# Two graph layers: neighbour sums, then relational attention, each with normalisation

A Trainium2 kernel in raw Bass, and a series of changes to it. Each change is traced through the code, then its result is given.

The kernel sorts edges into steps of 128, each step tied to one tile of destination nodes, and computes a neighbour-sum layer followed by an attention layer over typed edges. In the attention phase the batches hold 16 steps. The Pool engine gathers source rows into four `rows` slots, the scalar and vector engines turn scores into segment-wise softmax weights, and the tensor engine sums weighted rows per step into PSUM, which the vector engine adds to `acc`. `in_batches` runs one body per batch on the scalar, vector and tensor engines and overlaps preparing batch `i + 1`, scoring batch `i` and summing batch `i - 1`. Everything is ordered by hand-counted semaphores, several of which start with standing counts so that the first waits pass. A last loop divides by the denominators, adds the residual `x1_back`, normalises each row and stores it.

## The inputs

The reference program's inputs, by name, type and shape:

~~~text
x: float32 [6250, 256]
src: int32 [106250]
dst: int32 [106250]
edge_type_8: int32 [106250]
L0_gnn_w0: float32 [256, 256]
L0_gnn_w1: float32 [256, 256]
L1_gnn_W: float32 [8, 256, 256]
L1_gnn_attn_src: float32 [8, 32]
L1_gnn_attn_dst: float32 [8, 32]
~~~

## The kernel

This version passes the check below. Parts that the changes do not touch are left out, as marked.

~~~python
from contextlib import ExitStack
import concourse.bass as bass
from concourse import mybir
P = 128
F32 = mybir.dt.float32
BF16 = mybir.dt.bfloat16
I32 = mybir.dt.int32
I16 = mybir.dt.int16
ALU = mybir.AluOpType
ACT = mybir.ActivationFunctionType
X = mybir.AxisListType.X
BIG = 1.0e30
NO_NODE = 8191.0
LN_EPS = 1e-5
DEN_EPS = 1e-12
SLOPE = 0.2
def graph_layers(nc, x, xT, src, dst, etype, w0, w1, W, WT, attn_src, attn_dst, out):
    N, D = x.shape
    E = src.shape[0]
    R = W.shape[0]
    H, HD = attn_src.shape
    DC = D // P
    NT = -(-N // P) + 1
    NP_ = NT * P
    ET = -(-E // P)
    TAIL = E - (ET - 1) * P
    B = P // H
    NB = -(-(ET + NT - 2) // B)
    STEPS = B * NB
    BLK = -(-STEPS // P)
    KP = BLK * P
    FULL = (ET - 1) // P
    REST = (ET - 1) - FULL * P
    RH = R * H
    AW = D + H
    NACC = 4
    KW = 2 * P + 2
    SLOTS = B + 1
    assert D == H * HD and B * H == P
    def dram(name, shape, dt):
        return nc.dram_tensor(name, shape, dt, kind="Internal").ap()
    edge_rows_d = dram("edge_rows_d", [KP, 4 * P], F32)
    step_rows_d = dram("step_rows_d", [KP, P], I16)
    step_tile_d = dram("step_tile_d", [KP], I32)
    sums_d = [dram(f"sums_d{u}", [NP_, D], F32) for u in range(NACC)]
    ha_d = dram("ha_d", [NP_, R * AW], F32)
    x1_d = dram("x1_d", [NP_, D], F32)
    kl_d = dram("kl_d", [KP * H, KW], F32)
    feat_d = dram("feat_d", [3, KP * P], BF16)
    last_d = dram("last_d", [1 + KP], F32)
    first_d = dram("first_d", [KP + 1], F32)
    with ExitStack() as ctx:
        def sb(name, shape, dt):
            return ctx.enter_context(nc.sbuf_tensor(name, shape, dt))
        def sem(name):
            return ctx.enter_context(nc.semaphore(name))
        HALF = DC * NP_
        nodes = sb("nodes", [P, NT * AW], F32)
        region = sb("region", [P, 2 * HALF], F32)
        ZW = 4864 + NT * RH
        edge_z = sb("edge_z", [P, ZW], F32)
        type_t = sb("type_t", [P, KP], F32)
        local_t = sb("local_t", [P, KP], F32)
        idx_t = sb("idx_t", [P, KP], I32)
        ident = sb("ident", [P, P], F32)
        iota_row = sb("iota_row", [P, P], F32)
        before = sb("before", [P, P], BF16)
        nfeat = sb("nfeat", [P, P], BF16)
        pick = sb("pick", [P, H * SLOTS], F32)
        ones = sb("ones", [P, 1], F32)
        part = sb("part", [P, 1], F32)
# ... lines 72 to 74 left out
        ps = ctx.enter_context(nc.psum_tensor("ps", [P, 8, 512], F32))
        assert D * NT <= HALF
        def view(base, at, *shape):
            n = 1
            for s in shape:
                n *= s
            v = base[:, at:at + n]
            names = "abcd"[:len(shape)]
            if len(shape) > 1:
                v = v.rearrange(f"p ({' '.join(names)}) -> p {' '.join(names)}",
                                **{k: s for k, s in zip(names, shape)})
            return v
        o = 0
        rows_i = view(nodes, o, 3, BLK, P).bitcast(I32); o += 3 * BLK * P
        rows_f = view(nodes, o, BLK, 4 * P); o += BLK * 4 * P
        step_f = view(nodes, o, BLK, 4 * P); o += BLK * 4 * P
        firsts = view(nodes, o, KP); o += KP
        cmp = view(nodes, o, KP); o += KP
        step_local = view(nodes, o, BLK, P); o += BLK * P
        assert o <= NT * D
        o = 0
        dm = view(nodes, o, BLK, P + 1); o += BLK * (P + 1)
        valid = view(nodes, o, BLK, P); o += BLK * P
        kl_rows = view(nodes, o, BLK, KW); o += BLK * KW
        feats = [view(nodes, o + BLK * P // 2 * a, BLK * P // 2).bitcast(BF16)
                 .rearrange("p (b e) -> p b e", b=BLK) for a in range(3)]; o += 3 * BLK * P // 2
        near = view(nodes, o, BLK, P); o += BLK * P
        assert o <= BLK * 7 * P
        square = view(nodes, BLK * 11 * P, BLK, P).bitcast(I32)
        digit = view(nodes, BLK * 12 * P, BLK, P).bitcast(I32)
        w_nat = view(region, HALF + NT * D - R * DC * D, R, DC, D)
        SPLIT = (NT - R * DC) // 2
        o = 2 * KP + 2 * DC * D
        step16 = view(edge_z, o, BLK * P // 2).bitcast(I16).rearrange("p (b e) -> p b e", b=BLK); o += BLK * P
        misc = view(edge_z, o, 512); o += 512
        xs0 = [view(edge_z, o + DC * P * h, DC, P) for h in range(2)]; o += 2 * DC * P
        assert o <= ZW
        NZ = 800
        ki = misc[:, 0:8].bitcast(I32)
        kt = misc[:, 8:16].bitcast(I32)
        kf = misc[:, 16:24]
        kh = misc[:, 24:32]
        jfi = misc[:, 32:40].bitcast(I32)
        cf = misc[:, 40:48]
        i_f = misc[:, 48:56]
        j_f = misc[:, 56:64]
# ... lines 121 to 129 left out
        blk = misc[:, 264:264 + DC * 2 * H].rearrange("p (c n) -> p c n", c=DC)
        tile_row = sb("tile_row", [1, KP], I32)
        wab = sb("wab", [P, DC, 2 * RH], F32)
        xT_sb = view(region, 0, DC, NP_)
        y_sb = view(region, HALF, NT * D)
        o = 0
        src_t = view(edge_z, o, KP); o += KP
        trash_t = view(edge_z, o, KP); o += KP
        w0_sb = view(edge_z, o, DC, D); o += DC * D
        w1_sb = view(edge_z, o, DC, D); o += DC * D
# ... lines 140 to 156 left out
        xts = [view(edge_z, 2 * DC * P * h, 2, DC, P) for h in range(2)]
        o = 2 * KP
        assert 4 * DC * P + 2 * D <= o
        xn = [view(edge_z, 4 * DC * P, 2, D), view(edge_z, o + DC * D, 2, D)]; o += 2 * DC * D
# ... lines 161 to 167 left out
        rstd = [sb(f"rstd{h}", [P, 2], F32) for h in range(2)]
        acc = view(nodes, 0, NT * AW)
        o = 0
        rows = [view(region, o + B * AW * s, B, AW) for s in range(4)]; o += 4 * B * AW
# ... lines 172 to 181 left out
        kl = [view(edge_z, o + KW * h, KW) for h in range(2)]; o += 2 * KW
        s_row = [view(edge_z, o + P * h, P) for h in range(2)]; o += 2 * P
        z_row = [view(edge_z, o + P * h, P) for h in range(2)]; o += 2 * P
        run = view(edge_z, o, P); o += P
        peak = view(edge_z, o, P); o += P
        led = view(edge_z, o, P); o += P
        e_row = view(edge_z, o, P); o += P
        lev = view(edge_z, o, 4, H, SLOTS); o += 4 * H * SLOTS
        lev_W, lev_A, lev_K, lev_H = [view(edge_z, o - (4 - n) * H * SLOTS, H * SLOTS) for n in range(4)]
        fore = view(edge_z, o, H, SLOTS); o += H * SLOTS
        back = view(edge_z, o, H * SLOTS + 1); o += H * SLOTS + 1
        picked = [view(edge_z, o + H * SLOTS * n, H * SLOTS) for n in range(2)]; o += 2 * H * SLOTS
        hm = view(edge_z, o, 1); o += 1
        inits = view(edge_z, o, 2); o += 2
# ... lines 196 to 205 left out
        names = """pads_set edges_in weights_in wx_in iotas setup rows_stored firsts_made step_rows steps_stored
# ... lines 207 to 210 left out
            xn_made xt_ps xts_made ab_ps ab_copied tabs_in h_made h_copied
            begun idx_ready mask_made st_ps st_made b_made prod_made bsel_made ac_made turned z_out sloped
            run_made hm_made lev_ps lev_in swept picked_made fore_made drop_made carry_kept peaked shifted
            factors fm_made fm_ps scaled exps w_turned w_ready aparts sel_made acc_zero pool_turns msgs segs added
            den_made rden_made res_made sum_made fstats_made fstats_seen faggr_made fveps_made frstd_made
            fin_made""".split()
        (pads_set, edges_in, weights_in, wx_in, iotas, setup, rows_stored, firsts_made, step_rows, steps_stored,
# ... lines 218 to 221 left out
         xn_made, xt_ps, xts_made, ab_ps, ab_copied, tabs_in, h_made, h_copied,
         begun, idx_ready, mask_made, st_ps, st_made, b_made, prod_made, bsel_made, ac_made, turned, z_out, sloped,
         run_made, hm_made, lev_ps, lev_in, swept, picked_made, fore_made, drop_made, carry_kept, peaked, shifted,
         factors, fm_made, fm_ps, scaled, exps, w_turned, w_ready, aparts, sel_made, acc_zero, pool_turns, msgs, segs, added,
         den_made, rden_made, res_made, sum_made, fstats_made, fstats_seen, faggr_made, fveps_made, frstd_made,
         fin_made) = [sem(n) for n in names]
        row_in = [sem(f"row_in{h}") for h in range(2)]
        x0_x = [sem(f"x0_x{h}") for h in range(2)]
        parts_in = [sem(f"parts_in{h}") for h in range(2)]
        x1_kept = [sem(f"x1_kept{h}") for h in range(2)]
        feat_in = [sem(f"feat_in{h}") for h in range(2)]
        kl_in = [sem(f"kl_in{h}") for h in range(2)]
        x1_in = [sem(f"x1_in{h}") for h in range(2)]
        stored = [sem(f"stored{h}") for h in range(2)]
        h_stored = [sem(f"h_stored{h}") for h in range(2)]
        scattered = [[sem(f"scattered{h}{u}") for u in range(4)] for h in range(2)]
        gath = [[sem(f"gath{s}{q}") for q in range(4)] for s in range(4)]
        block = ctx.enter_context(nc.Block())
        ds = bass.ds
        NQ = STEPS // 4
        ITN = NT // 2
        ITS = NB
        assert NT % 2 == 0 and NT < ITS
        SU = {}
        def rows_left(eng, h, times):
            if isinstance(times, int) and times <= 0:
                return
            for u in range(4):
                eng.wait_ge(scattered[h][u], 16 * times)
        def read_tiles(eng, at, n):
            regs = [eng.alloc_register(f"tile{k}_{nc.next_id()}") for k in range(n)]
            eng.load(regs, tile_row[0:1, ds(at, n)])
            return [eng.snap(r, min_val=0, max_val=NT - 1) for r in regs]
        def in_pairs(eng, first, end, body):
            with eng.Fori(0, (end - first) // 2) as i:
                for n in range(first, first + 2):
                    body(2 * i + n, n % 2, i + n // 2)
            if (end - first) % 2:
                body(end - 1, (end - 1) % 2, (end - 1) // 2)
        def ring(s, turn, by):
            return (s + by) % 4, turn + (s + by) // 4
        def is_batch(b):
            return not isinstance(b, int) or 0 <= b < NB
        def in_batches(eng, body):
            for i in range(-1, NB + 1):
                body(i, i % 4, i // 4)
        @block.vector
        def _(v):
            n = [0]
            n = [0]
            def do(ins):
                n[0] += 1
                ins.then_inc(setup, 1)
                v.wait_ge(setup, n[0])
            for a, pad in enumerate((int(NO_NODE), 0, 0)):
                v.memset(rows_i[:, a, FULL, :], pad).then_inc(pads_set, 1)
            v.memset(zeros, 0.0).then_inc(pads_set, 1)
            v.memset(xT_sb[:, :, N:NP_], 0.0).then_inc(pads_set, 1)
            v.memset(minus_half[:, :], -0.5).then_inc(pads_set, 1)
            v.wait_ge(iotas, 2)
            do(v.tensor_copy(iota_row[:, :], it_i))
            do(v.tensor_copy(part[:, :], pt_i))
            do(v.tensor_copy(iota8[:, :], it_i[:, 0:R]))
# ... lines 285 to 303 left out
            v.wait_ge(firsts_made, 1)
            do(v.tensor_copy(firsts, ps[:, 4:6, :].rearrange("p a n -> p (a n)")[:, 0:KP]))
            for b in range(BLK):
                do(v.tensor_scalar(cmp[:, 1:ET], firsts[:, 1:ET], kf[:, b:b + 1], None, ALU.is_le))
# ... lines 308 to 431 left out
            def whole_steps():
                v.wait_ge(firsts_io, 16 * 3)
                do(v.tensor_tensor(kl_rows[:, :, P + 1], kl_rows[:, :, KW - 1], kl_rows[:, :, P], ALU.mult))
                SU["kl"] = n[0]
                v.memset(nodes[:, N // P * D:NT * D], 0.0).then_inc(nodes_padded, 1)
            match_sources(0)
            edge_features()
# ... lines 439 to 456 left out
            def normalise(it, par, turns):
                v.wait_ge(rstd_made, it + 1)
                v.wait_ge(xt_ps, it + 1)
                v.wait_ge(x1_kept[par], 16 * (turns + 1))
                for h in range(2):
                    v.tensor_scalar(xn[par][:, h, :], tmp[par][:, h, :], moments[par][:, h, 0:1],
                                    rstd[par][:, h:h + 1], ALU.subtract, ALU.mult).then_inc(xn_made, 1)
# ... lines 464 to 521 left out
            def weigh(b, s, q):
                if q == 0:
                    v.wait_ge(w_ready, b + 1)
                v.tensor_tensor(rows[s][:, 4 * q:4 * q + 4, 0:D].rearrange("p u (h d) -> p u h d", h=H),
                                rows[s][:, 4 * q:4 * q + 4, 0:D].rearrange("p u (h d) -> p u h d", h=H),
                                rows[s][:, 4 * q:4 * q + 4, D:AW].unsqueeze(3).to_broadcast([P, 4, H, HD]),
                                ALU.mult).then_inc(msgs, 1)
            def add_sums(b, q, tile):
                for u in range(4):
                    at = B * b + 4 * q + u
                    v.wait_ge(segs, at + 65)
                    v.wait_ge(added, at + 4)
                    if q == 0 and u == 0:
                        v.wait_ge(scaled, 2 * b + 2)
                    v.tensor_tensor(acc[:, ds(tile[u] * AW, AW)], ps[:, u, 0:AW], acc[:, ds(tile[u] * AW, AW)],
                                    ALU.add).then_inc(added, 1)
            def rescale(b, tile):
                v.wait_ge(fm_ps, b + 1)
                v.wait_ge(added, B * b + 4)
                by = ps[:, 6, 4 * RH:4 * RH + H]
                sums_at = acc[:, ds(tile * AW, D)].rearrange("p (h d) -> p h d", h=H)
                den_at = acc[:, ds(tile * AW + D, H)]
                v.scalar_tensor_tensor(out=sums_at, in0=by.unsqueeze(2).to_broadcast([P, H, HD]), scalar=1.0,
                                       in1=sums_at, op0=ALU.add, op1=ALU.mult).then_inc(scaled, 1)
                v.scalar_tensor_tensor(out=den_at, in0=by, scalar=1.0, in1=den_at,
                                       op0=ALU.add, op1=ALU.mult).then_inc(scaled, 1)
            tile_regs = [v.alloc_register(f"sum_tile{k}") for k in range(B)]
            def batch(i, s, t):
# ... lines 550 to 564 left out
                if c:
                    v.wait_ge(z_out, i + 1)
                    v.scalar_tensor_tensor(out=s_row[h], in0=z_row[h], scalar=SLOPE, in1=z_row[h],
                                           op0=ALU.mult, op1=ALU.max).then_inc(sloped, 1)
                if a:
                    weigh(i - 1, was, 1)
                if c:
                    v.wait_ge(sloped, i + 1)
                    turn = (4 * t + s) // 2 if isinstance(t, int) else 2 * t + s // 2
                    v.wait_ge(kl_in[h], 16 * (turn + 1))
                    v.tensor_tensor_scan(run, kl[h][:, 0:P], s_row[h], 0.0, ALU.mult, ALU.max).then_inc(run_made, 1)
                    v.tensor_tensor_reduce(out=led, in0=kl[h][:, P + 2:KW], in1=s_row[h], scale=1.0, scalar=0.0,
                                           op0=ALU.mult, op1=ALU.max, accum_out=hm).then_inc(hm_made, 1)
                if p:
# ... lines 579 to 581 left out
                if c:
                    v.wait_ge(lev_in, i + 1)
                    v.wait_ge(carry_kept, i + 1)
                    v.tensor_tensor_scan(fore.rearrange("p h k -> p (h k)"), lev_W, lev_A, 0.0,
                                         ALU.mult, ALU.max).then_inc(swept, 1)
                    v.tensor_tensor_scan(back[:, 0:H * SLOTS][:, ::-1], lev_K[:, ::-1], lev_H[:, ::-1], 0.0,
                                         ALU.mult, ALU.max).then_inc(swept, 1)
                if a:
                    weigh(i - 1, was, 2)
                if c:
                    v.wait_ge(swept, 2 * i + 2)
                    for n, ends in enumerate((fore.rearrange("p h k -> p (h k)"), back[:, 1:H * SLOTS + 1])):
                        v.tensor_tensor_reduce(out=picked[n], in0=ends, in1=pick[:, :], scale=1.0, scalar=0.0,
                                               op0=ALU.mult, op1=ALU.add,
                                               accum_out=inits[:, n:n + 1]).then_inc(picked_made, 1)
                    carry = lev[:, 1, :, 0]
                    v.tensor_tensor(top, carry, back[:, 0:H * SLOTS].rearrange("p (h k) -> p h k", h=H)[:, :, 0],
                                    ALU.max).then_inc(drop_made, 1)
                if p:
                    prepare(i + 1, s + 1, 1)
                if a:
                    add_sums(i - 1, 1, tile[8:12])
                if c:
                    v.wait_ge(picked_made, 2 * i + 2)
                    v.tensor_tensor_scan(peak, kl[h][:, 0:P], s_row[h], inits[:, 0:1], ALU.mult,
                                         ALU.max).then_inc(fore_made, 1)
                    v.wait_ge(drop_made, 2 * i + 1)
                    v.tensor_tensor(drop, carry, top, ALU.subtract).then_inc(drop_made, 1)
                    v.wait_ge(fore_made, i + 1)
                    v.tensor_tensor_scan(peak[:, ::-1], kl[h][:, 1:P + 1][:, ::-1], peak[:, ::-1], inits[:, 1:2],
                                         ALU.mult, ALU.max).then_inc(peaked, 1)
                if a:
                    weigh(i - 1, was, 3)
                if c:
                    v.wait_ge(peaked, i + 3)
                    v.tensor_tensor(s_row[h], s_row[h], peak, ALU.subtract).then_inc(shifted, 1)
                    v.wait_ge(drop_made, 2 * i + 2)
                    v.tensor_copy(carry, fore[:, :, B]).then_inc(carry_kept, 1)
                if p:
                    prepare(i + 1, s + 1, 2)
                if a:
                    add_sums(i - 1, 2, tile[12:16])
                if p:
                    prepare(i + 1, s + 1, 3)
                if c:
                    v.wait_ge(factors, i + 1)
                    v.tensor_scalar(fm, factor, 1.0, ident[:, 0:1], ALU.subtract, ALU.mult).then_inc(fm_made, 1)
            in_batches(v, batch)
            add_sums(NB - 1, 3, read_tiles(v, STEPS - 4, 4))
            v.wait_ge(added, STEPS + 4)
            for h in range(2):
                v.sem_inc(stored[h], 16)
            v.sem_inc(fin_made, 4)
            def finish(it, par):
                v.wait_ge(frstd_made, it + 1)
                for h in range(2):
                    v.wait_ge(stored[h], 16 * (it + 1))
                    v.tensor_scalar(fin[h], res[par][:, h, :], moments[par][:, h, 0:1], rstd[par][:, h:h + 1],
                                    ALU.subtract, ALU.mult).then_inc(fin_made, 1)
            def residual_sums(it, par, turns):
                x2 = res[par]
                two = acc[:, ds(2 * it * AW, 2 * AW)].rearrange("p (t n) -> p t n", t=2)
                v.tensor_scalar(den[:, 0, :, :], two[:, :, D:AW], DEN_EPS, None, ALU.add).then_inc(den_made, 1)
                v.wait_ge(den_made, it + 1)
                v.reciprocal(den[:, 1, :, :], den[:, 0, :, :]).then_inc(rden_made, 1)
                v.wait_ge(rden_made, it + 1)
                v.wait_ge(fin_made, 2 * it + 2)
                v.tensor_tensor(x2.rearrange("p t (h d) -> p t h d", h=H),
                                two[:, :, 0:D].rearrange("p t (h d) -> p t h d", h=H),
                                den[:, 1, :, :].unsqueeze(3).to_broadcast([P, 2, H, HD]), ALU.mult).then_inc(res_made, 1)
                if not (isinstance(it, int) and it == 0):
                    finish(it - 1, 1 - par)
                v.wait_ge(res_made, it + 1)
                v.wait_ge(x1_in[par], 16 * (turns + 1))
                v.tensor_tensor(x2, x2, x1_back[par], ALU.add).then_inc(sum_made, 1)
                v.wait_ge(sum_made, it + 3)
                for h in range(2):
                    v.bn_stats(stats[h][:, :], x2[:, h, :]).then_inc(fstats_made, 1)
                for h in range(2):
                    v.wait_ge(fstats_made, 2 * it + h + 1)
                    v.sem_inc(fstats_seen, 1)
                    v.bn_aggr(moments[par][:, h, :], stats[h][:, :]).then_inc(faggr_made, 1)
                v.wait_ge(faggr_made, 2 * it + 2)
                v.tensor_scalar(veps[par][:, :], moments[par][:, :, 1], LN_EPS, None, ALU.add).then_inc(fveps_made, 1)
            residual_sums(0, 0, 0)
            in_pairs(v, 1, ITN, residual_sums)
            finish(ITN - 1, (ITN - 1) % 2)
        @block.sync
        def _(sp):
            sp.wait_ge(pads_set, 3)
            for a, arr in enumerate((dst, src, etype)):
                sp.dma_start(rows_i[:, a, 0:FULL, :],
                             arr[0:FULL * P * P].rearrange("(b p e) -> p b e", p=P, e=P)).then_inc(edges_in, 16)
                sp.dma_start(rows_i[0:REST, a, FULL, :],
# ... lines 676 to 688 left out
            def zero_sums(u):
                sp.dma_start(sums_d[u].rearrange("(p n) w -> p (n w)", p=P).rearrange("p (a n) -> p a n", n=NZ),
                             zeros.unsqueeze(1).to_broadcast([P, HALF // NZ, NZ])).then_inc(zeroed, 16)
# ... lines 692 to 704 left out
            def source_rows(it):
                for q in range(4):
                    sp.wait_ge(eq_used, 4 * it + q + 1)
                    sp.dma_start(row16[q % 2][:, :, :],
                                 step_rows_d[ds(16 * it + 4 * q, 4), :].partition_broadcast(P)).then_inc(row_in[q % 2], 16)
# ... lines 710 to 714 left out
            sp.dma_start(last_d[0:1].rearrange("(a n) -> a n", a=1), dm[0:1, 0, 0:1]).then_inc(lasts_io, 16)
            sp.dma_start(last_d[1:1 + KP].rearrange("(b p) -> p b", p=P), dm[:, :, P],
                         allow_slow_non_contiguous=True).then_inc(lasts_io, 16)
            sp.wait_ge(lasts_io, 32)
            sp.dma_start(dm[:, :, 0], last_d[0:KP].rearrange("(b p) -> p b", p=P),
                         allow_slow_non_contiguous=True).then_inc(lasts_io, 16)
            source_rows(2)
# ... lines 722 to 725 left out
            sp.wait_ge(setup, SU["firsts_kept"])
            sp.dma_start(first_d[KP:KP + 1].rearrange("(a n) -> a n", a=1), dm[0:1, 0, 0:1]).then_inc(firsts_io, 16)
            sp.dma_start(first_d[0:KP].rearrange("(b p) -> p b", p=P), kl_rows[:, :, 0],
                         allow_slow_non_contiguous=True).then_inc(firsts_io, 16)
            sp.wait_ge(firsts_io, 32)
            sp.dma_start(kl_rows[:, :, P], first_d[1:KP + 1].rearrange("(b p) -> p b", p=P),
                         allow_slow_non_contiguous=True).then_inc(firsts_io, 16)
            source_rows(4)
# ... lines 734 to 742 left out
            NF = N // P
            sp.dma_start(nodes[:, 0:NF * D].rearrange("p (t w) -> p t w", w=D),
                         x[0:NF * P, :].rearrange("(t p) w -> p t w", p=P)).then_inc(x_in, 16)
            sp.dma_start(nodes[0:N - NF * P, NF * D:(NF + 1) * D], x[NF * P:N, :]).then_inc(x_in, 16)
            with sp.Fori(8, ITS) as it:
                source_rows(it)
            sp.wait_ge(sums_copied, NQ + 2)
# ... lines 750 to 752 left out
            def load_nodes(it, par, turns):
                sp.wait_ge(parts_used, it + 1)
                for u in range(NACC):
                    sp.dma_start(parts[par][:, u, :, :], sums_d[u][ds(2 * it * P, 2 * P), :]
                                 .rearrange("(t p) n -> p t n", p=P)).then_inc(parts_in[par], 16)
                sp.wait_ge(x0_ps, it + 1)
                sp.dma_start(x2t[par], xT_sb[:, :, ds(2 * it * P, 2 * P)]).then_inc(x0_x[par], 16)
            def keep_nodes(it, par):
                sp.wait_ge(xn_made, 2 * it + 6)
                sp.dma_start(x1_d[ds(2 * it * P, 2 * P), :].rearrange("(t p) n -> p t n", p=P),
                             xn[par]).then_inc(x1_kept[par], 16)
            def node_pair(it, par, turns):
                load_nodes(it, par, turns)
                keep_nodes(it - 2, par)
            load_nodes(0, 0, 0)
            load_nodes(1, 1, 0)
            in_pairs(sp, 2, ITN, node_pair)
            keep_nodes(ITN - 2, (ITN - 2) % 2)
            keep_nodes(ITN - 1, (ITN - 1) % 2)
            sp.wait_ge(begun, 1)
            def load_steps(b, par):
                sp.wait_ge(st_ps, 4 * b + 4)
                sp.dma_start(feat[par][0:3, :], feat_d[:, ds(B * P * b, B * P)]).then_inc(feat_in[par], 16)
                sp.wait_ge(peaked, b + 1)
                sp.dma_start(kl[par], kl_d[ds(P * b, P), :]).then_inc(kl_in[par], 16)
            in_pairs(sp, 0, NB, lambda b, par, turns: load_steps(b, par))
            def load_x1(it, par):
                sp.wait_ge(sum_made, it + 1)
                sp.dma_start(x1_back[par], x1_d[ds(2 * it * P, 2 * P), :]
                             .rearrange("(t p) n -> p t n", p=P)).then_inc(x1_in[par], 16)
            def store_out(it):
                for h in range(2):
                    sp.wait_ge(fin_made, 2 * it + h + 5)
                    sp.dma_start(out[ds((2 * it + h) * P, P), :], fin[h]).then_inc(stored[h], 16)
            load_x1(0, 0)
            load_x1(1, 1)
            def last_pair(it, par, turns):
                load_x1(it, par)
                store_out(it - 2)
            in_pairs(sp, 2, ITN, last_pair)
# ... lines 793 to 798 left out
        def _(g):
# ... lines 800 to 803 left out
            for b in range(BLK):
                g.indirect_dma_start(step_f[:, b, :], None, edge_rows_d,
                                     bass.IndirectOffsetOnAxis(ap=i_i[:, b:b + 1], axis=0),
                                     bounds_check=KP - 1, oob_is_err=True).then_inc(step_rows, 16)
            node_bound = g.snap(g.to_reg(NP_ - 1))
            row_bound = g.snap(g.to_reg(NP_ * R - 1))
# ... lines 810 to 823 left out
            scatter(0)
            with g.Fori(1, ITS) as it:
                scatter(it)
            def add_parts(it, par, turns):
                two = parts[par][:, 2:4, :, :]
                g.wait_ge(parts_in[par], 16 * NACC * (turns + 1))
                g.tensor_tensor(two[:, 0, :, :], two[:, 0, :, :], two[:, 1, :, :], ALU.add).then_inc(pooled, 1)
            def inverse_deviation(it, par):
                g.wait_ge(veps_made, it + 1)
                g.tensor_tensor(rstd[par][:, :], veps[par][:, :], minus_half[:, :], ALU.pow).then_inc(rstd_made, 1)
            def add_and_invert(it, par, turns):
                add_parts(it, par, turns)
                inverse_deviation(it - 1, 1 - par)
# ... lines 837 to 842 left out
            def gather(b, s):
                g.wait_ge(idx_ready, b + 1)
                for q in range(4):
                    g.wait_ge(segs, B * b + 4 * q + 4)
                    g.sem_inc(pool_turns, 1)
                    for u in range(4):
                        k = 4 * q + u
                        g.indirect_dma_start(rows[s][:, k, :], None, ha_rows,
                                             bass.IndirectOffsetOnAxis(ap=idx_slot[:, s % 2, k:k + 1], axis=0),
                                             bounds_check=row_bound, oob_is_err=True).then_inc(gath[s][q], 16)
            g.wait_ge(begun, 1)
            with g.Fori(0, NB // 4) as j:
                for s in range(4):
                    gather(4 * j + s, s)
            for b in range(NB // 4 * 4, NB):
                gather(b, b % 4)
            def finish(it, par, turns):
                g.wait_ge(fveps_made, it + 1)
                g.tensor_tensor(rstd[par][:, :], veps[par][:, :], minus_half[:, :], ALU.pow).then_inc(frstd_made, 1)
            in_pairs(g, 0, ITN, finish)
        @block.scalar
        def _(a):
# ... lines 865 to 867 left out
            def copy_x(it):
                for h in range(2):
                    a.wait_ge(y_ps, 2 * it + h + 1)
                    a.copy(xs0[h], xT_sb[:, :, ds((2 * it + h) * P, P)]).then_inc(y_x, 1)
            def copy_y(it):
                for h in range(2):
                    a.wait_ge(y_ps, 2 * it + h + 3)
                    a.copy(y_sb[:, ds((2 * it + h) * D, D)], ps[:, h, 0:D]).then_inc(y_done, 1)
            copy_x(0)
            with a.Fori(0, SPLIT) as it:
# ... lines 878 to 884 left out
            for b in range(BLK):
                a.wait_ge(tables_ps, b + 1)
                cols = slice(b * P, b * P + P)
                for n, t in ((1, type_t), (2, idx_t)):
                    a.copy(t[:, cols], ps[:, b % 2, n * P:n * P + P])
                a.copy(src_t[:, cols], ps[:, b % 2, 0:P]).then_inc(tables_out, 1)
            a.sem_inc(counts_copied, 2)
            a.sem_inc(sums_copied, 2)
            def copy_sums(it, q):
                h = q % 2
                a.wait_ge(sums_made, 4 * it + q + 3)
                rows_left(a, h, 2 * it + q // 2)
                a.copy(sums[h][:, :, :],
                       ps[:, 2 + 2 * h:4 + 2 * h, :].rearrange("p b (u n) -> p (b u) n", u=2)).then_inc(sums_copied, 1)
            def evacuate(it):
                for q in range(4):
                    a.wait_ge(counts_made, 4 * it + q + 3)
                    a.wait_ge(sums_made, 4 * it + q + 1)
                    a.copy(counts[q % 2], ps[:, q % 2, :].rearrange("p (u e) -> p u e", u=4)).then_inc(counts_copied, 1)
                    if q:
                        copy_sums(it, q - 1)
                copy_sums(it, 3)
            a.wait_ge(zeroed, 16 * NACC)
            evacuate(0)
            with a.Fori(1, ITS) as it:
                evacuate(it)
            for h in range(2):
# ... lines 912 to 917 left out
            def copy_nodes(it, par):
                a.wait_ge(xt_ps, it + 3)
                a.copy(xts[par], ps[:, 2, :].rearrange("p (h c n) -> p h c n", h=2, c=DC)).then_inc(xts_made, 1)
            def copy_tables(it):
                for h in range(2):
                    tile = 2 * it + h
                    a.wait_ge(h_stored[h], 16 * (it + 1))
                    for q in range(4):
                        a.wait_ge(h_made, 4 * tile + q + 1)
                        a.copy(h_out[h][:, 2 * q:2 * q + 2, 0:D],
                               ps[:, 4 + q, :].rearrange("p (r n) -> p r n", r=2)).then_inc(h_copied, 1)
                    a.wait_ge(ab_ps, tile + 1)
                    a.copy(b_sb[:, ds(tile * RH, RH)], ps[:, 3, RH:2 * RH])
                    a.copy(h_out[h][:, :, D:AW],
                           ps[:, 3, 0:RH].rearrange("p (r n) -> p r n", r=R)).then_inc(ab_copied, 1)
                    a.wait_ge(h_copied, 4 * tile + 8)
                    a.wait_ge(ab_copied, tile + 2)
                    a.dma_start(ha_d[ds(tile * P, P), :], h_out[h].rearrange("p r w -> p (r w)")).then_inc(h_stored[h], 16)
            def node_pair(it, par, turns):
                copy_nodes(it - 1, 1 - par)
                copy_tables(it - 2)
# ... lines 939 to 943 left out
            def indices(b, par):
                a.copy(idx_slot[:, par, :], idx_t[:, ds(B * b, B)]).then_inc(idx_ready, 1)
            indices(0, 0)
            indices(1, 1)
            a.wait_ge(begun, 1)
            a.sem_inc(st_made, 1)
            def node_rows(b, q):
                g = 4 * b + q
                a.wait_ge(st_ps, g + 9)
                a.wait_ge(b_made, g + 1)
                a.activation(st[q % 2].rearrange("p u e -> p (u e)"), ps[:, 4, :], ACT.Relu).then_inc(st_made, 1)
            def distances(b, q):
                for u in range(4):
                    last = a.activation(apart[q % 2][:, u, :], iota_row[:, :], ACT.Abs,
                                        bias=local_t[:, ds(B * b + 4 * q + u, 1)], scale=-1.0)
                last.then_inc(aparts, 1)
            def one_hots(b, q):
                a.wait_ge(aparts, 4 * b + q + 1)
                a.wait_ge(segs, B * b + 4 * q + 52)
                a.activation(sel[q].rearrange("p u e -> p (u e)"), apart[q % 2].rearrange("p u e -> p (u e)"), ACT.Relu,
                             bias=ones[:, 0:1], scale=-1.0).then_inc(sel_made, 1)
            def batch(i, s, t):
                h = s % 2
                p, w, c = is_batch(i + 1), is_batch(i - 1), is_batch(i)
                if c:
                    for q in range(4):
                        a.wait_ge(gath[s][q], 64 * (t + 1))
                    a.copy(a_c[h], rows[s][:, :, D:AW]).then_inc(ac_made, 1)
                    if not isinstance(i, int) or i + 2 < NB:
                        indices(i + 2, h)
                if w:
                    distances(i - 1, 1)
                if p:
                    node_rows(i + 1, 0)
                if w:
                    one_hots(i - 1, 1)
                if c:
                    a.wait_ge(turned, i + 1)
                    a.copy(z_row[h], ps[:, 7, 0:P]).then_inc(z_out, 1)
                if w:
                    distances(i - 1, 2)
                if p:
                    node_rows(i + 1, 1)
                if w:
                    one_hots(i - 1, 2)
                if c:
                    a.wait_ge(lev_ps, i + 1)
                    both = ps[:, 7, :].rearrange("p (a k h) -> p a h k", a=4, h=H)
                    a.copy(lev[:, 0:2, :, 1:SLOTS], both[:, 0:2, :, :])
                    a.copy(lev[:, 2:4, :, 0:B], both[:, 2:4, :, :]).then_inc(lev_in, 1)
                if w:
                    distances(i - 1, 3)
                if p:
                    node_rows(i + 1, 2)
                if w:
                    one_hots(i - 1, 3)
                if c:
# ... lines 1001 to 1004 left out
                if c:
                    distances(i, 0)
                    a.wait_ge(shifted, i + 1)
                    a.activation(e_row, s_row[h], ACT.Exp).then_inc(exps, 1)
                    one_hots(i, 0)
                    a.wait_ge(w_turned, i + 1)
                    a.copy(rows[s][:, :, D:AW], ps[:, 7, 0:P].rearrange("p (k h) -> p k h", k=B)).then_inc(w_ready, 1)
            in_batches(a, batch)
        @block.tensor
        def _(t):
# ... lines 1015 to 1021 left out
            def y_products(it):
                for h in range(2):
                    t.wait_ge(y_x, 2 * it + h + 1)
                    t.wait_ge(y_done, 2 * it + h + 1)
                    for c in range(DC):
                        mm = t.matmul(ps[:, h, 0:D], lhsT=xs0[h][:, c, :], rhs=w1_sb[:, c, :],
                                      start=(c == 0), stop=(c == DC - 1))
                    mm.then_inc(y_ps, 1)
            with t.Fori(0, SPLIT) as it:
                y_products(it)
            t.wait_ge(setup, SU["blk"])
# ... lines 1033 to 1039 left out
            mm.then_inc(wab_ps, 1)
            with t.Fori(SPLIT, ITN) as it:
                y_products(it)
            t.wait_ge(y_done, NT + 2)
# ... lines 1044 to 1058 left out
            def sum_rows(it, q, tile):
                h = q % 2
                t.wait_ge(counts_copied, 4 * it + q + 3)
                t.wait_ge(sums_copied, 4 * it + q + 1)
                for u in range(4):
                    mm = t.matmul(ps[:, 2 + 2 * h + u // 2, (u % 2) * D:(u % 2) * D + D], lhsT=counts[h][:, u, :],
                                  rhs=y_sb[:, ds(tile[4 * q + u] * D, D)], start=True, stop=True)
                mm.then_inc(sums_made, 1)
            with t.Fori(0, ITS) as it:
                tile = read_tiles(t, 16 * it, 16)
                for q in range(4):
# ... lines 1070 to 1083 left out
            def first_product(it, par, turns):
                t.wait_ge(x0_x[par], 16 * (turns + 1))
                t.wait_ge(x0_used, it + 1)
                for h in range(2):
                    for c in range(DC):
                        mm = t.matmul(ps[:, par, h * D:(h + 1) * D], lhsT=x2t[par][:, c, h * P:(h + 1) * P],
                                      rhs=w0_sb[:, c, :], start=(c == 0), stop=(c == DC - 1))
                mm.then_inc(x0_ps, 1)
            def turn_nodes(it, par):
                t.wait_ge(xn_made, 2 * it + 6)
                t.wait_ge(xts_made, it + 1)
                for h in range(2):
                    for c in range(DC):
                        mm = t.transpose(ps[:, 2, (h * DC + c) * P:(h * DC + c + 1) * P],
                                         xn[par][:, h, c * P:(c + 1) * P], ident[:, :])
                mm.then_inc(xt_ps, 1)
# ... lines 1100 to 1114 left out
            def node_pair(it, par, turns):
                first_product(it, par, turns)
                turn_nodes(it - 1, 1 - par)
                tables(it - 2, par)
# ... lines 1119 to 1131 left out
            def node_rows(b, s, t4, q):
                g = 4 * b + q
                if q == 0:
                    turn = b // 2 if isinstance(b, int) else 2 * t4 + s // 2
                    t.wait_ge(feat_in[s % 2], 16 * (turn + 1))
                t.wait_ge(st_made, g + 1)
                t.matmul(ps[:, 4, :], lhsT=nfeat[:, :], rhs=feat[s % 2][:, 4 * P * q:4 * P * q + 4 * P],
                         start=True, stop=True).then_inc(st_ps, 1)
            def destination_scores(b, q, tile):
                g = 4 * b + q
                t.wait_ge(st_made, g + 2)
                t.wait_ge(prod_made, g + 1)
                if q == 1 and is_batch(b - 2):
                    t.wait_ge(scaled, 2 * b - 2)
                for u in range(4):
                    mm = t.matmul(ps[:, 5 + q % 2, RH * u:RH * u + RH], lhsT=st[q % 2][:, u, :],
                                  rhs=b_sb[:, ds(tile[4 * q + u] * RH, RH)], start=True, stop=True)
                mm.then_inc(b_made, 1)
            def sum_edges(b, s, q):
                t.wait_ge(msgs, 4 * b + q + 1)
                t.wait_ge(sel_made, 4 * b + q + 1)
                for u in range(4):
                    t.wait_ge(added, B * b + 4 * q + u + 1)
                    t.matmul(ps[:, u, 0:AW], lhsT=sel[q][:, u, :], rhs=rows[s][:, 4 * q + u, :],
                             start=True, stop=True).then_inc(segs, 1)
# ... lines 1157 to 1201 left out
def kernel(x, src, dst, edge_type_8, L0_gnn_w0, L0_gnn_w1, L1_gnn_W, L1_gnn_attn_src, L1_gnn_attn_dst):
# ... lines 1203 to 1216 left out
    aps = {k: nc.dram_tensor(k + "_in", a.shape, mybir.dt.from_np(a.dtype), kind="ExternalInput").ap()
           for k, a in arrays.items()}
    out = nc.dram_tensor("out", (n, d), F32, kind="ExternalOutput").ap()
# ... lines 1220 to 1223 left out
~~~

## The check

Each version is built for the chip and then run in the instruction-level simulator with its race detector on. The run must end, and the outputs must be finite and agree with the reference within bounds. A version can fail by a data race (a PSUM bank conflict among them), a semaphore race, a deadlock, NaN or inf, wrong values, a read of memory that it has not written, or a refusal by the build. The simulator fills memory that was never written with NaN and refuses most reads of bytes that still belong to an earlier tile.

## Change 1, to the kernel above

~~~diff
--- before.py
+++ after.py
@@ -241,6 +241,7 @@
         NQ = STEPS // 4
         ITN = NT // 2
         ITS = NB
+        LOOPS = (NB - 3) // 4
         assert NT % 2 == 0 and NT < ITS
         SU = {}
         def rows_left(eng, h, times):
@@ -263,7 +264,12 @@
         def is_batch(b):
             return not isinstance(b, int) or 0 <= b < NB
         def in_batches(eng, body):
-            for i in range(-1, NB + 1):
+            for i in range(-1, 2):
+                body(i, i % 4, i // 4)
+            with eng.Fori(0, LOOPS) as j:
+                for n in range(2, 6):
+                    body(4 * j + n, n % 4, j + n // 4)
+            for i in range(2 + 4 * LOOPS, NB + 1):
                 body(i, i % 4, i // 4)
         @block.vector
         def _(v):
~~~

The change replaces the fully unrolled batch loop of `in_batches` with three peeled batches, an engine loop of `LOOPS` turns of four, and a peeled remainder. Two things are to be checked: whether every neighbouring batch that a looped body touches, up to `indices(i + 2, h)`, lies within range, and whether the slot and turn numbers passed inside the loop give the same buffers and wait counts as before.

A looped body has `i = 4 * j + n` with `n` from 2 to 5 and `j` below `LOOPS = (NB - 3) // 4`, so `i` runs from 2 to `4 * LOOPS + 1`, which never exceeds `NB - 2`. `is_batch` answers True there untested, and `i - 1`, `i` and `i + 1` all lie in 1 to `NB - 1`. `indices(i + 2, h)` reaches `NB` only if `NB` is 3 modulo 4. `KP` is `BLK` times eight 16-step batches, an even number of batches, and `NB` is then odd, so `idx_t` has written columns for batch `NB`. That copy follows the `gath[s][q]` waits of batch `i`, the last user of slot `h`, and `gather` never asks `idx_ready` for more than `NB`.

`n % 4` equals `i % 4`, and `j + n // 4` equals `i // 4`: `n` of 2 and 3 gives slots 2 and 3 at turn `j`, 4 and 5 give slots 0 and 1 at turn `j + 1`. Four gathers of 16 per use match `64 * (t + 1)`. For `kl_in[h]`, `2 * t + s // 2` equals `(4 * t + s) // 2`. Buffers and counts stay the same.

Verdict: it passes the check.

Result: the version passed the check.

## Change 2, on top of change 1

~~~diff
--- before.py
+++ after.py
@@ -660,7 +660,7 @@
                 v.wait_ge(res_made, it + 1)
                 v.wait_ge(x1_in[par], 16 * (turns + 1))
                 v.tensor_tensor(x2, x2, x1_back[par], ALU.add).then_inc(sum_made, 1)
-                v.wait_ge(sum_made, it + 3)
+                v.wait_ge(sum_made, it + 1)
                 for h in range(2):
                     v.bn_stats(stats[h][:, :], x2[:, h, :]).then_inc(fstats_made, 1)
                 for h in range(2):
~~~

The change lowers the count of `sum_made` for which `residual_sums` waits before `bn_stats`, from `it + 3` to `it + 1`. Two things are to be checked: whether `sum_made` reaches `it + 1` only after this turn's addition into `x2` has landed, and whether the wait in `load_x1` still keeps `x1_back[par]` unwritten until the addition that reads it has finished.

Each turn's addition, `v.tensor_tensor(x2, x2, x1_back[par], ALU.add)`, raises `sum_made` by one. In the version it starts from, turn `it` waits for `it + 3` after only `it + 1` additions, so at least two counts stand before the loop; `load_x1` for `it = 2` reuses `x1_back[0]` at a count of 3, which protects addition 0 only if exactly two stand. With the changed line, turn 0 waits for 1, and the standing 2 already satisfies it while the addition is in flight. The next instruction, `v.bn_stats(stats[h][:, :], x2[:, h, :])` at `h = 0`, reads the `x2` that the addition is writing, and no other wait lies between them. The Trainium skill's VectorE page says the flush between two Vector ops is no data-visibility fence, so a same-engine read-after-write needs a semaphore. This is a data race on `res[0]`.

`load_x1` still waits for `it + 1`: two standing counts plus `it - 1` additions, the last being turn `it - 2`, the previous reader of `x1_back[par]`. That place holds; the statistics are what break.

Verdict: it fails with a data race.

Result: the version failed with a data race.

~~~text
RaceCondition: Single-core race (core 0)
READ(region) without proper synchronization with prior op WRITE(region) which is DVE instruction #6355, but this READ is only synchronized with DVE instructions through #6354.
Prior Instruction I-3177 : DVE TensorTensor wait:S[x1_in0]>=16 out=[dt.float32@region_set+32:[[25600, 128], [1, 512]]] in=[dt.float32@region_set+32:[[25600, 128], [1, 512]], dt.float32@sums0_set:[[1024, 128], [1, 512]]] op=AluOpType.add  update:S[sum_made]++1
Current Instruction I-3179 : DVE BNStats wait:S[sum_made]>=1 out=[dt.float32@stats0_set:[[6, 128], [1, 6]]] in=[dt.float32@region_set+32:[[25600, 128], [1, 256]]]  update:S[fstats_made]++1
~~~

## Change 3, to the kernel above

~~~diff
--- before.py
+++ after.py
@@ -771,7 +771,7 @@
             keep_nodes(ITN - 1, (ITN - 1) % 2)
             sp.wait_ge(begun, 1)
             def load_steps(b, par):
-                sp.wait_ge(st_ps, 4 * b + 4)
+                sp.wait_ge(st_ps, 4 * b + 1)
                 sp.dma_start(feat[par][0:3, :], feat_d[:, ds(B * P * b, B * P)]).then_inc(feat_in[par], 16)
                 sp.wait_ge(peaked, b + 1)
                 sp.dma_start(kl[par], kl_d[ds(P * b, P), :]).then_inc(kl_in[par], 16)
@@ -979,7 +979,7 @@
                     one_hots(i - 1, 1)
                 if c:
                     a.wait_ge(turned, i + 1)
-                    a.copy(z_row[h], ps[:, 7, 0:P]).then_inc(z_out, 1)
+                    a.activation(s_row[h], ps[:, 7, 0:P], ACT.Prelu, alpha=SLOPE).then_inc(sloped, 1)
                 if w:
                     distances(i - 1, 2)
                 if p:
~~~

The change lowers the `st_ps` count awaited before `feat[par]` is loaded, and has the scalar engine write `s_row[h]` by a Prelu that increments `sloped`, instead of copying to `z_row[h]`. Two things are to be checked: whether `st_ps` at `4 * b + 1` means that every matmul reading the old `feat[par]` has finished, and whether each remaining wait on `z_out` and `sloped` is matched by its increments.

On the scalar engine `node_rows` reads matmul `g`'s output after `a.wait_ge(st_ps, g + 9)`, and that matmul is the increment numbered `g + 1`, so eight counts stand beforehand. Likewise `v.wait_ge(peaked, i + 3)` follows scan `i`, so two counts of `peaked` stand. `load_steps` for `b = 0` and `b = 1` therefore passes at once, and for `b = 2` it waits for `4 * 2 + 1 = 9`, which is eight plus the `q = 0` matmul of batch 0. SP then rewrites `feat[0][0:3, :]` with batch 2. The `q = 1` matmul of batch 0 still has to read columns 512 to 1023 of `feat[0]`; it waits only for `st_made` at 2, since `feat_in` is awaited at `q == 0` alone, for 16. Nothing orders that read against the new load: a data race, and possibly wrong features on a chip too.

`z_out` loses the increment that paired with `v.wait_ge(z_out, i + 1)`, so the vector engine would starve there, and `sloped` would count only the Prelu, the vector op behind that wait never being reached. That second fault lies in body `i = 0`; batch 0's node rows are made in body `i = -1`, so the race is met first.

Verdict: it fails with a data race.

Result: the version failed with a data race.

~~~text
RaceCondition: Single-core race (core 0)
READ(region) without proper synchronization with prior op WRITE(region) that updates feat_in0 to 32, but this READ only waited on feat_in0 >= 16. The prior op is SDMA packets on HWDGE queue of SP (qSPDynamicHW) engines 0,1,2 (#417 on engine 0).
Prior Instruction I-14579 :  SP DMACopy out=[dt.bfloat16@region_set+39936:[[51200, 3], [1, 2048]], R64[SP_bcreg0_lo:SP_bcreg0_hi]] in=[dt.bfloat16@feat_d_set:R[SP_tmp_14577][[114688, 3], [1, 2048]], R64[SP_bcreg0_lo:SP_bcreg0_hi]] queue=qSPDynamicHW mode=Copy oob_is_err=True cce_op=AluOpType.bypass single_packet=False ant_dge_precooked=True  update:S[feat_in0]+=16
[cut]
~~~
